# A change to a kernel

A Trainium2 kernel in raw Bass. Each change is traced through the code before it is run; then its result is given, and at the end why.

## The inputs

From the reference program:

~~~python
kernel_name = 'mk_flamingo_gated_d1_seqx_r4_d6c0cb'
~~~

The reference program's inputs, by name, type and shape:

~~~text
x: float32 [8, 256, 256]
ctx_1024: float32 [8, 120, 256]
mask_Bx1xS2_bk0: bool [8, 1, 120]
g_xattn: float32 [1]
g_ffn: float32 [1]
L0_xattn_W_out: float32 [256, 256]
L0_xattn_scale: float32 []
L0_xattn_log_C: float32 []
L0_ffn_W_gate: float32 [256, 8]
L0_ffn_W_in: float32 [8, 256, 1024]
L0_ffn_b_in: float32 [8, 1024]
L0_ffn_W_out: float32 [8, 1024, 256]
L0_ffn_b_out: float32 [8, 256]
~~~

## The kernel

This version passes the check below. Parts that the changes do not touch are left out, as marked.

~~~python
import math
from contextlib import ExitStack
import concourse.bass as bass
from concourse import mybir
def flamingo_layer(nc, x, keys_dram, vals_dram, mask_cols, scalars, wo_t, w_gate, w_in, b_in,
                   w_out, b_out, out):
    f32 = mybir.dt.float32
    f32r = mybir.dt.float32r
    bf16 = mybir.dt.bfloat16
    i32 = mybir.dt.int32
    u32 = mybir.dt.uint32
    u8 = mybir.dt.uint8
    ALU = mybir.AluOpType
    ACT = mybir.ActivationFunctionType
    AX = mybir.AxisListType
    P = 128
    B, S, D = x.shape
    NK = vals_dram.shape[1]
    H = 16
    DH = D // H
    DC = D // P
    ST = S // P
    NT = B * ST
    TOK = B * S
    E = w_gate.shape[1]
    F = w_in.shape[2]
    FC = F // P
    TOPK = 2
    PARTS = ((0, 0), (0, 1), (1, 0))
    EPS = 1e-5
    MASKED = -1e30
    EXP_ROOM = 80.0
    ROWS = 32
    RG = P // ROWS
    PH = ROWS // DH
    SUMS = DC * PH * ST
    CH = H // DC
    AT_START = 18
    SLOT = 256
    SS = SLOT // P
    LEAST = 2
    MAXT = TOPK * TOK // SLOT + LEAST * E
    PAY = D + 4
    PAYS = 3
    NB = TOK // SLOT
    NPAIR = E // 2
    CAP = TOK + 2 * SLOT
    EARLY = 2
    CLOSED = B - 3
    LOADS = [(0, ST), (ST, 2 * ST), (2 * ST, NT // 2), (NT // 2, NT)]
    HP = FC // 2
    slots_dram = nc.dram_tensor("slot_rows", (E * CAP, PAY), f32, kind="Internal").ap()
    with ExitStack() as stack:
        first_half = stack.enter_context(ExitStack())
        def sb(name, shape, dt=f32, until=stack):
            return until.enter_context(nc.sbuf_tensor(name, shape, dt))
        def sem(name):
            return stack.enter_context(nc.semaphore(name))
        def pair_of(make):
            return [make(0), make(1)]
# ... lines 61 to 63 left out
        scal2 = sb("scal2", [P, 4])
# ... lines 65 to 107 left out
        TOTAL = 2 * E - 1
        w_in_raw = pair_of(lambda i: sb(f"w_in_raw{i}", [P, DC, F]))
        w_out_raw = pair_of(lambda i: sb(f"w_out_raw{i}", [P, FC, D]))
        w_in_sb = [sb("w_in_sb0", [P, 2, DC, F], f32r)]
        w_out_sb = [sb("w_out_sb0", [P, 2, FC, D], f32r)]
        b_in_sb = sb("b_in_sb", [P, E, FC])
        b_in_now = pair_of(lambda i: sb(f"b_in_now{i}", [P, FC]))
        warm = sb("warm", [P, 1])
        b_out_sb = sb("b_out_sb", [P, E, D])
        pad = sb("pad", [P, SS, PAY])
        tail = sb("tail", [P, SS, PAY - D])
        second = sb("second", [P, SS])
        wdiff = sb("wdiff", [P, SS])
        wgt = sb("wgt", [P, SS])
        dest_f = sb("dest_f", [P, SS])
# ... lines 123 to 134 left out
        first_half.close()
        w_in_sb.append(sb("w_in_sb1", [P, 2, DC, F], f32r))
        w_out_sb.append(sb("w_out_sb1", [P, 2, FC, D], f32r))
        xs = sb("xs", [P, SS, PAY])
        xs_t = sb("xs_t", [P, 2, DC, SLOT], f32r)
        hid = sb("hid", [P, FC, SLOT])
        hid_parts = sb("hid_parts", [P, 2, FC, SLOT], f32r)
        y_sb = sb("y_sb", [P, SS, D])
        b_wgt = sb("b_wgt", [P, SS, D])
        bank = stack.enter_context(nc.psum_tensor("bank", [P, 8, 512], f32))
        SC = bank[:, 0:4, :]
        TQ = bank[:, 4, :]
        AT = bank[:, 5, :]
        AV = bank[:, 6, :]
        SV = bank[:, 7, 0:P]
        RB = bank[:, 7, :]
        LATE = B - 2
        def rank_bank(b):
            return AV if b == LATE else AT
        def gate_bank(b):
            return rank_bank(b)[:, 0:ST * E].rearrange("p (s e) -> p s e", s=ST)
        HB = [bank[:, i, :] for i in range(HP)]
        XT = bank[:, 4, :]
        YB = [bank[:, 6 + s, :] for s in range(SS)]
        def sems(*names):
            return [sem(n) for n in names]
        x_in = [sem(f"x_in{c}") for c in range(len(LOADS))]
        scal_in, mask_in, wo_in, wg_in, bias_in = sems("scal_in", "mask_in", "wo_in", "wg_in", "bias_in")
# ... lines 163 to 184 left out
        w_in_in = pair_of(lambda i: sem(f"w_in_in{i}"))
        w_out_in = pair_of(lambda i: sem(f"w_out_in{i}"))
        w_in_high, w_out_high, w_split, second_out, gelu_high, gelu_full, hid_low, xs_high = sems(
            "w_in_high", "w_out_high", "w_split", "second_out", "gelu_high", "gelu_full", "hid_low", "xs_high")
        b_in_done, xs_in, xs_free, tx_done, xs_t_done, h_done, y_done, y_sb_done = sems(
            "b_in_done", "xs_in", "xs_free", "tx_done", "xs_t_done", "h_done", "y_done", "y_sb_done")
        meta_step, b_wgt_done, y_sent = sems("meta_step", "b_wgt_done", "y_sent")
        front_out, closed, next_high, next_low = sems("front_out", "closed", "next_high", "next_low")
        x_view = x.rearrange("b (s p) d -> p (b s) d", p=P)
        slots_view = slots_dram.rearrange("(e t s p) w -> e t p s w", e=E, s=SS, p=P)
        sums_view = out[0:TOK, :].rearrange("(t p) d -> p t d", p=P)
        w_in_view = w_in.rearrange("e (c p) f -> e p c f", p=P)
        w_out_view = w_out.rearrange("e (c p) d -> e p c d", p=P)
        def value(eng, v):
            return eng.to_reg(v)
        def sent_by(i, b):
            return 16 * TOPK * ST * ((b + PAYS - 1 - i) // PAYS)
        def later(b, n):
            return type(b) is not int or b >= n
        def end_with_pad(eng, e, done):
            row = eng.value_load(plan[0:1, bass.ds(e + 2 * E, 1)], min_val=0, max_val=(E - 1) * CAP + SLOT + TOK)
            eng.dma_start(slots_dram[bass.ds(row, SLOT), :].rearrange("(s p) w -> p s w", p=P), pad[:, :, :]
                          ).then_inc(done, 16)
        block = stack.enter_context(nc.Block())
        @block.sync
        def _(sp):
            def load_x(c):
                t0, t1 = LOADS[c]
                sp.dma_start(x_all[:, t0:t1, :], x_view[:, t0:t1, :]).then_inc(x_in[c], 16)
            def load_keys(b):
                sp.dma_start(keys_raw[:, b, :, :], keys_dram[b]).then_inc(keys_in[b], 16)
            def load_vals(b):
                sp.dma_start(vals[:, b, :, :], vals_dram[b]).then_inc(vals_in[b], 16)
# ... lines 218 to 231 left out
            load_vals(B - 1)
            sp.wait_ge(pad_done, 2 + SS)
            for e in range(EARLY):
                sp.dma_start(slots_view[e, 0], pad[:, :, :]).then_inc(front_out, 16)
            for e in range(1, E):
                sp.dma_start(slots_view[e, 2], pad[:, :, :]).then_inc(second_out, 16)
            def base_rows(b):
                sp.wait_ge(x2_done, b + 1)
                sp.dma_start(sums_view[:, b * ST:(b + 1) * ST, :], x_all[:, b * ST:(b + 1) * ST, :]).then_inc(base_out, 16)
# ... lines 241 to 245 left out
            sp.wait_ge(xs_free, 1)
            sp.dma_start(xs[:, :, :], slots_view[0, 0]).then_inc(xs_in, 16)
            base_rows(B - 2)
            sp.wait_ge(xs_free, 2)
            sp.dma_start(xs[:, :, :], slots_view[1, 0]).then_inc(xs_in, 16)
            base_rows(B - 1)
            sp.wait_ge(w_split, 1)
            sp.dma_start(w_in_raw[0][:, :, :], w_in_view[2]).then_inc(w_in_in[0], 16)
            sp.dma_start(w_out_raw[0][:, :, :], w_out_view[2]).then_inc(w_out_in[0], 16)
            sp.wait_ge(plan_done, 1)
            end_with_pad(sp, 0, pad_out)
            def all_sent():
                for i in range(PAYS):
                    sp.wait_ge(sent[i], sent_by(i, B))
            def load_slots(e, filled=None):
                first = sp.value_load(plan[0:1, bass.ds(e, 1)], min_val=0, max_val=MAXT)
                count = sp.value_load(plan[0:1, bass.ds(e + 3 * E, 1)], min_val=1, max_val=NB)
                if filled is not None:
                    filled()
                with sp.Fori(0, count) as t:
                    sp.wait_ge(pad_out, e * 16 + 16)
                    sp.wait_ge(xs_free, first + t + 1)
                    sp.dma_start(xs[:, :, :], slots_view[e, t + 1]).then_inc(xs_in, 16)
                return first
            def next_weights(e, i, first):
                sp.wait_ge(w_split, first + 1)
                sp.dma_start(w_in_raw[i][:, :, :], w_in_view[e + 2]).then_inc(w_in_in[i], 16)
                sp.dma_start(w_out_raw[i][:, :, :], w_out_view[e + 2]).then_inc(w_out_in[i], 16)
            def slots_then(e, i, weights=True, more=True, filled=None):
                first = load_slots(e, filled)
                if more:
                    end_with_pad(sp, e + 1, pad_out)
                if weights:
                    next_weights(e, i, first)
            slots_then(0, 0, weights=False, filled=all_sent)
            load_slots(1)
            end_with_pad(sp, 2, pad_out)
            sp.wait_ge(next_low, 2 * DC)
            sp.dma_start(w_in_raw[1][:, :, :], w_in_view[3]).then_inc(w_in_in[1], 16)
            sp.dma_start(w_out_raw[1][:, :, :], w_out_view[3]).then_inc(w_out_in[1], 16)
            with sp.Fori(1, NPAIR - 1) as i:
                slots_then(2 * i, 0)
# ... lines 288 to 295 left out
        def _(pool):
# ... lines 297 to 306 left out
            def rstd(b, mv, ve, done_in, ve_done, r, done_out):
                pool.wait_ge(done_in, b + 1)
                pool.tensor_scalar(ve[:, :], mv[:, :, 1], EPS, None, ALU.add).then_inc(ve_done, 1)
                pool.wait_ge(ve_done, b + 1)
                pool.tensor_tensor(r[:, :], ve[:, :], minus_half[:, :], ALU.pow).then_inc(done_out, 1)
            def choice(b):
                pool.wait_ge(gap_done, b + 1)
                pool.tensor_tensor(egap[:, :], euler[:, :], gap[:, :], ALU.pow).then_inc(egap_done, 1)
            def send(b, between=None, choose_next=False):
                i = b % PAYS
                pool.wait_ge(egap_done, b + 1)
                pool.wait_ge(den_done, 2 * b + 2)
                pool.tensor_scalar(pay[i][:, :, D], den[:, :], scal2[:, 3:4], None, ALU.mult).then_inc(w_done, 1)
                pool.tensor_copy(pay[i][:, :, D + 2], idx[:, 0, :])
                pool.tensor_copy(pay[i][:, :, D + 3], tok_id[:, b * ST:(b + 1) * ST])
# ... lines 322 to 335 left out
            def step(b):
                if 0 <= b - 2:
                    choice(b - 2)
                if 0 <= b - 1 < B:
                    rstd(b - 1, mv2, ve2, mv2_done, ve2_done, rstd2, rstd2_done)
                if 0 <= b - 2:
                    send(b - 2, b + 3 if b + 3 < B else None)
                elif b + 3 < B:
                    rstd(b + 3, mv1, ve1, mv1_done, ve1_done, rstd1, rstd1_done)
# ... lines 345 to 377 left out
            step(1)
            pool.wait_ge(pad_done, 2 + SS)
            pool.dma_start(out[TOK:TOK + SLOT, :].rearrange("(s p) d -> p s d", p=P), pad[:, :, 0:D]
                           ).then_inc(y_sent, 16)
            pool.wait_ge(front_out, 16 * EARLY)
            step(2)
            pool.wait_ge(second_out, 16 * (E - 1))
# ... lines 385 to 402 left out
            def expert(e):
                first = pool.value_load(plan[0:1, bass.ds(e, 1)], min_val=0, max_val=MAXT)
                end = pool.value_load(plan[0:1, bass.ds(e + E, 1)], min_val=1, max_val=MAXT)
                with pool.Fori(first, end) as t:
                    results(t)
# ... lines 408 to 413 left out
        def _(act):
            act.dma_start(scal[:, :], scalars.partition_broadcast(P)).then_inc(scal_in, 16)
            act.dma_start(mask_u8[:, :], mask_cols).then_inc(mask_in, 16)
            act.wait_ge(scal_in, 16)
            act.activation(scal2[:, 2:4], scal[:, 2:4], ACT.Tanh).then_inc(scal_done, 1)
            act.activation(scal2[:, 0:1], scal[:, 0:1], ACT.Copy, scale=float(DH) ** -0.5
                           ).then_inc(scal_done, 1)
            act.activation(scal2[:, 1:2], scal[:, 1:2], ACT.Exp).then_inc(c_done, 1)
            act.wait_ge(scal_done, 2)
            act.wait_ge(c_done, 1)
            def queries(b):
                act.wait_ge(tq_done, b + 1)
                if b >= 2:
                    act.wait_ge(sc_done, (b - 1) * DC)
                act.activation(q_t[b % 2][:, 0, :, :], TQ.rearrange("p (c q) -> p c q", c=DC), ACT.Copy
                               ).then_inc(q_high, 1)
            def keep_values(b):
                act.wait_ge(av_done, 2 * b + 2)
                if b >= 1:
                    act.wait_ge(proj_done, b)
                act.activation(att_t[:, :, :], AV.rearrange("p (c q) -> p c q", c=DC), ACT.Copy).then_inc(av_kept, 1)
            def bounded(b, c):
                if c == 0 and b >= 2:
                    act.wait_ge(av_done, 2 * (b - 1))
                act.wait_ge(sc_done, b * DC + (c + 1))
                act.activation(probs[:, b % 2, c * CH:(c + 1) * CH, :],
                               SC[0:NK, :, :].rearrange("k r (h q) -> k (r h) q", q=S),
                               ACT.Tanh, scale=scal2[0:NK, 0:1]).then_inc(tanh_done, 1)
            def weigh(b, half):
                if b == 0 and half == 0:
                    act.wait_ge(shift_done, 3)
                act.wait_ge(tanh_done, b * DC + (half + 1))
                both = probs[:, b % 2, half * CH:(half + 1) * CH, :]
                act.activation(both, both, ACT.Exp, bias=key_bias[:, b:b + 1], scale=scal2[0:NK, 1:2]
                               ).then_inc(exp_done, 1)
            def xn2_turned(b):
                act.wait_ge(t2_done, b + 1)
                if b >= 1:
                    act.wait_ge(gate_done, b)
                act.activation(xn2_t[:, :, :], TQ.rearrange("p (c q) -> p c q", c=DC), ACT.Copy
                               ).then_inc(xn2_t_done, 1)
            def step(b):
                if b < B:
                    bounded(b, 0)
                if 0 <= b - 2 < B:
                    xn2_turned(b - 2)
                if 0 <= b - 1 < B - 1:
                    keep_values(b - 1)
                if b < B:
                    weigh(b, 0)
                    bounded(b, 1)
                if b + 1 < B:
                    queries(b + 1)
                if b < B:
                    weigh(b, 1)
                if b == B - 1:
                    act.wait_ge(av_done, 2 * (B - 1))
                    act.wait_ge(w_in_in[1], 16)
                    act.activation(w_in_sb[1][:, 0, :, :], w_in_raw[1][:, :, :], ACT.Copy).then_inc(next_high, 1)
                    keep_values(b)
            act.dma_start(wo_sb[:, :, :], wo_t.rearrange("(c p) f -> p c f", p=P)).then_inc(wo_in, 16)
# ... lines 475 to 477 left out
            step(1)
            act.dma_start(b_in_sb[:, :, :], b_in).then_inc(bias_in, 16)
            act.dma_start(w_in_raw[0][:, :, :], w_in_view[0]).then_inc(w_in_in[0], 16)
            step(2)
            act.dma_start(w_out_raw[0][:, :, :], w_out_view[0]).then_inc(w_out_in[0], 16)
            step(3)
            act.dma_start(b_out_sb[:, :, :], b_out.partition_broadcast(P)).then_inc(bias_in, 16)
            step(4)
            step(5)
            act.dma_start(w_in_raw[1][:, :, :], w_in_view[1]).then_inc(w_in_in[1], 16)
            act.dma_start(w_out_raw[1][:, :, :], w_out_view[1]).then_inc(w_out_in[1], 16)
            for b in range(6, B):
                step(b)
            act.wait_ge(w_out_in[1], 16)
            act.activation(w_out_sb[1][:, 0, :, :], w_out_raw[1][:, :, :], ACT.Copy).then_inc(next_high, 1)
            xn2_turned(B - 2)
            act.activation(warm[:, :], scal2[:, 0:1], ACT.Gelu)
            def gelus(i, t, pairs):
                for m in pairs:
                    act.wait_ge(h_done, t * HP + (m + 1))
                    for out, done in ((hid_parts[:, 0], gelu_high), (hid, gelu_full)):
                        for k in range(2):
                            ins = act.activation(out[:, 2 * m + k, :], HB[m][:, k * SLOT:(k + 1) * SLOT],
                                                 ACT.Gelu, bias=b_in_now[i][:, 2 * m + k:2 * m + k + 1])
                        ins.then_inc(done, 1)
            act.wait_ge(b_in_done, EARLY)
            gelus(0, 0, (0,))
            xn2_turned(B - 1)
            gelus(0, 0, (1, 2, 3))
            gelus(1, 1, range(HP))
            def expert(e, i):
                first = act.value_load(plan[0:1, bass.ds(e, 1)], min_val=0, max_val=MAXT)
                end = act.value_load(plan[0:1, bass.ds(e + E, 1)], min_val=1, max_val=MAXT)
                act.wait_ge(b_in_done, e + 1)
                with act.Fori(first, end) as t:
                    gelus(i, t, range(HP))
# ... lines 514 to 518 left out
        def _(dve):
            def rows(b, s):
                return x_all[:, b * ST + s, :]
            def stats(b, bn, mv, bnd, mvd):
                for s in range(ST):
                    ins = dve.bn_stats(bn[:, s, :], rows(b, s))
                ins.then_inc(bnd, 1)
                dve.wait_ge(bnd, b + 1)
                for s in range(ST):
                    ins = dve.bn_aggr(mv[:, s, :], bn[:, s, :])
                ins.then_inc(mvd, 1)
            def stats1(b):
                stats(b, bn1, mv1, bn1_done, mv1_done)
            def norm1(b):
                dve.wait_ge(rstd1_done, b + 1)
                if b >= 1:
                    dve.wait_ge(tq_done, b)
                for s in range(ST):
                    ins = dve.tensor_scalar(xn[:, s, :], rows(b, s), mv1[:, s, 0:1], rstd1[:, s:s + 1],
                                            ALU.subtract, ALU.mult)
                ins.then_inc(xn_done, 1)
            def split_keys(b):
                if b >= 2:
                    dve.wait_ge(sc_done, (b - 1) * DC)
                dve.wait_ge(keys_in[b], 16)
                dve.tensor_copy(keys[b % 2][:, 0, :, :], keys_raw[:, b, :, :]).then_inc(khi_done, 1)
                dve.wait_ge(khi_done, b + 1)
                dve.tensor_tensor(keys[b % 2][:, 1, :, :], keys_raw[:, b, :, :], keys[b % 2][:, 0, :, :], ALU.subtract
                                  ).then_inc(klo_done, 1)
            def low_query(b):
                dve.wait_ge(q_high, b + 1)
                dve.tensor_tensor(q_t[b % 2][:, 1, :, :], TQ.rearrange("p (c q) -> p c q", c=DC), q_t[b % 2][:, 0, :, :],
                                  ALU.subtract).then_inc(q_low, 1)
            def invert(b):
                dve.wait_ge(sums_done, b + 1)
                if b >= 1:
                    dve.wait_ge(rb_done, b)
                dve.reciprocal(inv_sum[:, :], SV).then_inc(inv_done, 1)
            def attend(b):
                dve.wait_ge(av_kept, b + 1)
                dve.wait_ge(rb_done, b + 1)
                dve.tensor_tensor(att_t[:, :, :], att_t[:, :, :], RB.rearrange("p (c q) -> p c q", c=DC), ALU.mult
                                  ).then_inc(att_done, 1)
            def residual(b):
                dve.wait_ge(proj_done, b + 1)
                both = x_all[:, b * ST:(b + 1) * ST, :]
                dve.scalar_tensor_tensor(both, AT.rearrange("p (s d) -> p s d", s=ST), scal2[:, 2:3], both,
                                         ALU.mult, ALU.add).then_inc(x2_done, 1)
                dve.wait_ge(x2_done, b + 1)
                stats(b, bn2, mv2, bn2_done, mv2_done)
            def norm2(b):
                if b >= PAYS:
                    dve.wait_ge(sent[b % PAYS], sent_by(b % PAYS, b))
                dve.wait_ge(rstd2_done, b + 1)
                for s in range(ST):
                    ins = dve.tensor_scalar(pay[b % PAYS][:, s, 0:D], rows(b, s), mv2[:, s, 0:1], rstd2[:, s:s + 1],
                                            ALU.subtract, ALU.mult)
                ins.then_inc(xn2_done, 1)
            def choose(b):
                dve.wait_ge(gate_done, b + 1)
                after = b + 1
                gt = gate_bank(b)
                for s in range(ST):
                    ins = dve.max(top_v[:, s, :], gt[:, s, :])
                ins.then_inc(topv_done, 1)
                dve.wait_ge(topv_done, after)
                for s in range(ST):
                    ins = dve.max_index(top_i[:, s, :], top_v[:, s, :], gt[:, s, :])
                ins.then_inc(topi_done, 1)
                if b >= 1:
                    dve.wait_ge(egap_done, b)
                dve.tensor_tensor(gap[:, :], top_v[:, :, 1], top_v[:, :, 0], ALU.subtract).then_inc(gap_done, 1)
                dve.wait_ge(topi_done, after)
                if b >= 1:
                    dve.wait_ge(pay_done, b)
                dve.tensor_copy(idx[:, :, :].rearrange("p k s -> p s k"), top_i[:, :, 0:TOPK]).then_inc(idx_done, 1)
                dve.wait_ge(idx_done, after)
                dve.tensor_tensor(onehot[:, :, :, :].rearrange("p k s e -> p (k s) e"),
                                  idx[:, :, :].rearrange("p k s -> p (k s)").unsqueeze(2).to_broadcast([P, TOPK * ST, E]),
                                  e_iota[:, :, :], ALU.is_equal).then_inc(onehot_done, 1)
                dve.wait_ge(onehot_done, after)
                dve.tensor_tensor(member[:, :, :], onehot[:, 0, :, :], onehot[:, 1, :, :], ALU.add
                                  ).then_inc(member_done, 1)
            def slots(b):
                i = b % PAYS
                dve.wait_ge(egap_done, b + 1)
                dve.tensor_scalar(den[:, :], egap[:, :], 1.0, None, ALU.add).then_inc(den_done, 1)
                after = b + 1
                dve.wait_ge(rank_done, after)
                if b == CLOSED:
                    dve.wait_ge(closed, 1)
                rk = rank_bank(b)
                in_tile = rk[:, 0:ST * E].rearrange("p (s e) -> p s e", s=ST)
                of_tile = rk[:, ST * E:2 * ST * E].rearrange("p (s e) -> p s e", s=ST)
                dve.tensor_tensor(base[:, 1, :], base[:, 0, :], of_tile[:, 0, :], ALU.add).then_inc(base_done, 1)
                dve.wait_ge(den_done, 2 * b + 1)
                dve.reciprocal(den[:, :], den[:, :]).then_inc(den_done, 1)
                dve.wait_ge(base_done, b + 1)
                dve.tensor_tensor(pos[:, :, :], in_tile, base[:, :, :], ALU.add).then_inc(pos_done, 1)
                dve.wait_ge(pos_done, after)
                dve.tensor_tensor(base[:, 0, :], base[:, 1, :], of_tile[:, 1, :], ALU.add).then_inc(rank_read, 1)
                dve.tensor_tensor(picked[:, :, :, :].rearrange("p k s e -> p k (s e)"),
                                  onehot[:, :, :, :].rearrange("p k s e -> p k (s e)"),
                                  pos[:, :, :].rearrange("p s e -> p (s e)").unsqueeze(1).to_broadcast([P, TOPK, ST * E]),
                                  ALU.mult).then_inc(picked_done, 1)
                dve.wait_ge(picked_done, after)
                dve.tensor_reduce(slot_f[:, :, :].rearrange("p k s -> p (k s)"),
                                  picked[:, :, :, :].rearrange("p k s e -> p (k s) e"), axis=AX.X, op=ALU.add
                                  ).then_inc(slot_done, 1)
                dve.wait_ge(slot_done, after)
                dve.tensor_copy(slot_i[i][:, :, :], slot_f[:, :, :]).then_inc(slots_done, 1)
                if after == CLOSED:
                    dve.wait_ge(rank_read, after)
                    dve.tensor_tensor(base[:, 0, 0:EARLY], base[:, 0, 0:EARLY], first_row[:, 0:EARLY], ALU.max
                                      ).then_inc(closed, 1)
            def b_in_of(e, i):
                dve.tensor_copy(b_in_now[i][:, :], b_in_sb[:, bass.ds(e, 1), :].squeeze(1)).then_inc(b_in_done, 1)
            def first_weights(b):
                if b == 3:
                    dve.wait_ge(w_in_in[0], 16)
                    dve.tensor_copy(w_in_sb[0][:, 0, :, :], w_in_raw[0][:, :, :]).then_inc(w_in_high, 1)
                if b == 4:
                    dve.wait_ge(w_out_in[0], 16)
                    dve.tensor_copy(w_out_sb[0][:, 0, :, :], w_out_raw[0][:, :, :]).then_inc(w_out_high, 1)
                    dve.wait_ge(w_in_high, 1)
                if b in (5, 6):
                    c = b - 5
                    dve.tensor_tensor(w_in_sb[0][:, 1, c, :], w_in_raw[0][:, c, :], w_in_sb[0][:, 0, c, :], ALU.subtract)
                if b == 7:
                    dve.wait_ge(bias_in, 32)
                    for e in range(EARLY):
                        b_in_of(e, e)
                    dve.wait_ge(w_out_high, 1)
                    for c in range(2):
                        half = slice(c * HP, (c + 1) * HP)
                        ins = dve.tensor_tensor(w_out_sb[0][:, 1, half, :], w_out_raw[0][:, half, :],
                                                w_out_sb[0][:, 0, half, :], ALU.subtract)
                    ins.then_inc(w_split, 1)
            def half_of_w_in(i, c):
                return [w[:, bass.ds(c, 1), :].squeeze(1) for w in (w_in_raw[i], w_in_sb[i][:, 0, :, :], w_in_sb[i][:, 1, :, :])]
            def half_of_w_out(i, c):
                return [w[:, bass.ds(c * HP, HP), :] for w in (w_out_raw[i], w_out_sb[i][:, 0, :, :], w_out_sb[i][:, 1, :, :])]
            def high_w_in(i, c, n, t):
                raw, high, _ = half_of_w_in(i, c)
                dve.wait_ge(w_in_in[i], n * 16 + 16)
                dve.tensor_copy(high, raw)
            def low_w_in(i, c, t):
                raw, high, low = half_of_w_in(i, c)
                dve.wait_ge(hid_low, t * HP + 1)
                dve.tensor_tensor(low, raw, high, ALU.subtract)
            def high_w_out(i, c, n, t):
                raw, high, _ = half_of_w_out(i, c)
                dve.wait_ge(w_out_in[i], n * 16 + 16)
                dve.tensor_copy(high, raw)
            def low_w_out(i, c, t):
                raw, high, low = half_of_w_out(i, c)
                dve.wait_ge(hid_low, t * HP + 2)
                dve.tensor_tensor(low, raw, high, ALU.subtract).then_inc(w_split, 1)
            dve.wait_ge(x_in[0], 16)
            stats1(0)
# ... lines 679 to 697 left out
            def step(b):
                if 0 <= b - 1 < B:
                    invert(b - 1)
                if b + 1 < B:
                    split_keys(b + 1)
                if 0 <= b - 1 < B:
                    attend(b - 1)
                if 0 <= b - 2:
                    choose(b - 2)
                if b + 2 < B:
                    norm1(b + 2)
                if b + 1 < B:
                    low_query(b + 1)
                first_weights(b)
                if 0 <= b - 1 < B:
                    residual(b - 1)
                if 0 <= b - 2:
                    slots(b - 2)
                if b == B - 1:
                    invert(b)
                if 0 <= b - 1 < B:
                    norm2(b - 1)
                if b + 3 < B:
                    stats1(b + 3)
# ... lines 722 to 729 left out
            def link(ins):
                count[0] += 1
                ins.then_inc(route_step, 1)
                dve.wait_ge(route_step, count[0])
# ... lines 734 to 746 left out
            def turned(t, between=None):
                dve.wait_ge(tx_done, t + 1)
                turned_x = (XT if later(t, 1) else HB[HP - 1]).rearrange("p (c q) -> p c q", c=DC)
                dve.tensor_copy(xs_t[:, 0, :, :], turned_x).then_inc(xs_high, 1)
                if between is not None:
                    attend(between)
                dve.wait_ge(xs_high, t + 1)
                dve.tensor_tensor(xs_t[:, 1, :, :], turned_x, xs_t[:, 0, :, :], ALU.subtract).then_inc(xs_t_done, 1)
            def keep_tail(t):
                if later(t, 1):
                    dve.wait_ge(meta_step, 5 * t)
                dve.tensor_copy(tail[:, :, :], xs[:, :, D:PAY]).then_inc(xs_free, 1)
            def meta(e, t):
                dve.wait_ge(xs_free, t + 2)
                dve.tensor_scalar(second[:, :], tail[:, :, 2], e_iota[:, 0, bass.ds(e, 1)], None, ALU.not_equal
                                  ).then_inc(meta_step, 1)
                dve.tensor_tensor(wdiff[:, :], tail[:, :, 1], tail[:, :, 0], ALU.subtract).then_inc(meta_step, 1)
                dve.wait_ge(meta_step, 5 * t + 2)
                dve.tensor_tensor(wdiff[:, :], wdiff[:, :], second[:, :], ALU.mult).then_inc(meta_step, 1)
                dve.tensor_copy(dest_f[:, :], tail[:, :, 3]).then_inc(meta_step, 1)
                dve.wait_ge(meta_step, 5 * t + 4)
                dve.tensor_tensor(wgt[:, :], wdiff[:, :], tail[:, :, 0], ALU.add).then_inc(meta_step, 1)
            def low(m, t):
                dve.wait_ge(gelu_full, t * HP + (m + 1))
                dve.tensor_tensor(hid_parts[:, 1, 2 * m:2 * m + 2, :], hid[:, 2 * m:2 * m + 2, :],
                                  hid_parts[:, 0, 2 * m:2 * m + 2, :], ALU.subtract).then_inc(hid_low, 1)
            def weigh_bias(e, t):
                dve.wait_ge(meta_step, 5 * t + 5)
                if later(t, 1):
                    dve.wait_ge(y_sb_done, t * SS + 1)
                for s in range(SS):
                    ins = dve.tensor_scalar(b_wgt[:, s, :], b_out_sb[:, bass.ds(e, 1), :].squeeze(1),
                                            wgt[:, s:s + 1], None, ALU.mult)
                ins.then_inc(b_wgt_done, 1)
            def rows_out(t, splits=False):
                dve.wait_ge(y_sent, t * (16 * SS) + 16)
                ins = dve.tensor_copy(dest_i[:, :], dest_f[:, :])
                if not splits:
                    ins.then_inc(w_split, 1)
                dve.wait_ge(b_wgt_done, t + 1)
                for s in range(SS):
                    dve.wait_ge(y_done, t * SS + (s + 1))
                    dve.scalar_tensor_tensor(y_sb[:, s, :], YB[s][:, 0:D], wgt[:, s:s + 1], b_wgt[:, s, :],
                                             ALU.mult, ALU.add).then_inc(y_sb_done, 1)
            def low_next_w_in(c):
                if c == 0:
                    dve.wait_ge(next_high, 1)
                dve.tensor_tensor(w_in_sb[1][:, 1, c, :], w_in_raw[1][:, c, :], w_in_sb[1][:, 0, c, :], ALU.subtract
                                  ).then_inc(next_low, 1)
            def low_next_w_out(c):
                if c == 0:
                    dve.wait_ge(next_high, 2)
                half = slice(c * HP, (c + 1) * HP)
                dve.tensor_tensor(w_out_sb[1][:, 1, half, :], w_out_raw[1][:, half, :], w_out_sb[1][:, 0, half, :],
                                  ALU.subtract).then_inc(next_low, 1)
            last = B - 1
            turned(0, between=last)
            keep_tail(0)
            low_next_w_in(0)
            residual(last)
            choose(last - 1)
            norm2(last)
            slots(last - 1)
            low(0, 0)
            meta(0, 0)
            choose(last)
            low(1, 0)
            low_next_w_in(1)
            slots(last)
            low(2, 0)
            low(3, 0)
            turned(1)
            keep_tail(1)
            weigh_bias(0, 0)
            make_plan()
            rows_out(0)
            meta(1, 1)
            for c in range(2):
                low_next_w_out(c)
            weigh_bias(1, 1)
            for m in range(HP):
                low(m, 1)
            turned(2)
            keep_tail(2)
            rows_out(1)
            def expert(e, i, n, more=True):
                first = dve.value_load(plan[0:1, bass.ds(e, 1)], min_val=0, max_val=MAXT)
                end = dve.value_load(plan[0:1, bass.ds(e + E, 1)], min_val=1, max_val=MAXT)
                if more:
                    b_in_of(e + 1, 1 - i)
                n_next = n + 1 if i else n
                with dve.Fori(first, end) as t:
                    half = (t - first) % 2
                    meta(e, t)
                    weigh_bias(e, t)
                    if more:
                        high_w_in(1 - i, half, n_next, t)
                    low(0, t)
                    if more:
                        low_w_in(1 - i, half, t)
                        high_w_out(1 - i, half, n_next, t)
                    for m in range(1, HP):
                        low(m, t)
                    turned(t + 1)
                    if more:
                        low_w_out(1 - i, half, t)
                    keep_tail(t + 1)
                    rows_out(t, more)
# ... lines 855 to 859 left out
            total = dve.value_load(plan[0:1, TOTAL:TOTAL + 1], min_val=E, max_val=MAXT)
            dve.wait_ge(y_sent, total * (16 * SS) + 16)
            dve.memset(wgt[:, :], 0.0)
        @block.tensor
        def _(pe):
            def turn(dst, src):
                for s in range(ST):
                    for c in range(DC):
                        ins = pe.transpose(dst[:, c * S + s * P:c * S + (s + 1) * P], src[:, s, c * P:(c + 1) * P],
                                           ident[:, :])
                return ins
            def turn_queries(b):
                pe.wait_ge(xn_done, b + 1)
                if b >= 3:
                    pe.wait_ge(xn2_t_done, b - 2)
                elif b >= 1:
                    pe.wait_ge(q_low, b)
                turn(TQ, xn).then_inc(tq_done, 1)
# ... lines 878 to 916 left out
            def spread(b):
                pe.wait_ge(inv_done, b + 1)
                if b == 0:
                    pe.wait_ge(sel_done, DC * ST)
                for c in range(DC):
                    for s in range(ST):
                        ins = pe.matmul(RB[:, c * S + s * P:c * S + (s + 1) * P], sel[:, c, s, :], inv_sum[:, :],
                                        start=True, stop=True)
                ins.then_inc(rb_done, 1)
            def project(b):
                pe.wait_ge(att_done, b + 1)
                if b == B - 1:
                    pe.wait_ge(rank_read, LATE)
                elif b >= 1:
                    pe.wait_ge(topi_done, b)
                for s in range(ST):
                    for c in range(DC):
                        ins = pe.matmul(AT[:, s * D:(s + 1) * D], att_t[:, c, s * P:(s + 1) * P], wo_sb[:, c, :],
                                        start=(c == 0), stop=(c == DC - 1))
                ins.then_inc(proj_done, 1)
            def turn_xn2(b):
                pe.wait_ge(xn2_done, b + 1)
                pe.wait_ge(q_low, min(b + 3, B))
                if b >= 1:
                    pe.wait_ge(xn2_t_done, b)
                turn(TQ, pay[b % PAYS]).then_inc(t2_done, 1)
            def gate(b):
                pe.wait_ge(xn2_t_done, b + 1)
                if b == LATE:
                    pe.wait_ge(av_kept, B)
                else:
                    pe.wait_ge(x2_done, b + 1)
                    if 1 <= b < LATE:
                        pe.wait_ge(rank_read, b)
                gt = gate_bank(b)
                for s in range(ST):
                    for c in range(DC):
                        ins = pe.matmul(gt[:, s, :], xn2_t[:, c, s * P:(s + 1) * P], wg_sb[:, c, :],
                                        start=(c == 0), stop=(c == DC - 1))
                ins.then_inc(gate_done, 1)
            def rank(b):
                pe.wait_ge(member_done, b + 1)
                if b < LATE:
                    pe.wait_ge(x2_done, b + 2)
                rk = rank_bank(b)
                flat = member[:, :, :].rearrange("p s e -> p (s e)")
                pe.matmul(rk[:, 0:ST * E], tri[:, :], flat, start=True, stop=True)
                pe.matmul(rk[:, ST * E:2 * ST * E], all_ones[:, :], flat, start=True, stop=True).then_inc(rank_done, 1)
            def step(b):
                if b < B:
                    scores(b, 1)
                if 0 <= b - 1 < B:
                    spread(b - 1)
                if 0 <= b - 2:
                    gate(b - 2)
                if b + 1 < B:
                    turn_queries(b + 1)
                if 0 <= b - 1 < B:
                    project(b - 1)
                if b < B:
                    values(b, 0)
                if b + 1 < B:
                    scores(b + 1, 0)
                if 0 <= b - 2:
                    rank(b - 2)
                if b < B:
                    values(b, 1)
                if 0 <= b - 1 < B:
                    turn_xn2(b - 1)
            def keep_busy(n):
                for _ in range(n):
                    pe.matmul(AT[:, 0:P], ident[:, :], ident[:, :], start=True, stop=True)
# ... lines 989 to 993 left out
            pe.wait_ge(wo_in, 16)
            step(1)
            pe.wait_ge(wg_in, 16)
            pe.wait_ge(consts_done, 1)
            for b in range(2, B - 1):
                step(b)
            def turn_slots(t):
                pe.wait_ge(xs_in, (t + 1) * 16)
                turn(XT if later(t, 1) else HB[HP - 1], xs).then_inc(tx_done, 1)
            def first_product(i, t, ms):
                for m in ms:
                    for c in range(DC):
                        for w_part, x_part in PARTS:
                            ins = pe.matmul(HB[m // 2][:, (m % 2) * SLOT:(m % 2 + 1) * SLOT],
                                            w_in_sb[i][:, w_part, c, m * P:(m + 1) * P], xs_t[:, x_part, c, :],
                                            start=(c == 0 and (w_part, x_part) == PARTS[0]),
                                            stop=(c == DC - 1 and (w_part, x_part) == PARTS[-1]))
                    if m % 2:
                        ins.then_inc(h_done, 1)
            def high_rows(i, t, s, ms):
                if ms[0] == 0:
                    pe.wait_ge(y_sb_done, t * SS + s if later(t, 1) else 1)
                for m in ms:
                    if m % 2 == 0 and s == 0:
                        pe.wait_ge(gelu_high, t * HP + (m // 2 + 1))
                    for w_part in range(2):
                        pe.matmul(YB[s][:, 0:D], hid_parts[:, 0, m, s * P:(s + 1) * P],
                                  w_out_sb[i][:, w_part, m, :], start=(m == 0 and w_part == 0), stop=False)
            def low_rows(i, t, s):
                for m in range(FC):
                    if m % 2 == 0 and s == 0:
                        pe.wait_ge(hid_low, t * HP + (m // 2 + 1))
                    ins = pe.matmul(YB[s][:, 0:D], hid_parts[:, 1, m, s * P:(s + 1) * P],
                                    w_out_sb[i][:, 0, m, :], start=False, stop=(m == FC - 1))
                ins.then_inc(y_done, 1)
            def second_product(i, t, turn_next=None):
                high_rows(i, t, 0, range(FC))
                high_rows(i, t, 1, range(HP))
                low_rows(i, t, 0)
                if turn_next is not None:
                    turn_slots(turn_next)
                high_rows(i, t, 1, range(HP, FC))
                low_rows(i, t, 1)
# ... lines 1037 to 1044 left out
            pe.wait_ge(tanh_done, B * DC)
            turn_slots(0)
            spread(last)
            turn_xn2(last - 1)
            project(last)
            gate(last - 1)
            pe.wait_ge(w_split, 1)
            pe.wait_ge(xs_t_done, 1)
            first_product(0, 0, (0, 1, 2))
            rank(last - 1)
            first_product(0, 0, (3,))
            turn_xn2(last)
            first_product(0, 0, (4,))
            gate(last)
            first_product(0, 0, (5, 6))
            rank(last)
            first_product(0, 0, (7,))
            pe.wait_ge(xn2_t_done, B)
            turn_slots(1)
            pe.wait_ge(rank_read, LATE + 1)
            second_product(0, 0)
            pe.wait_ge(xs_t_done, 2)
            pe.wait_ge(next_low, DC)
            first_product(1, 1, range(FC))
            pe.wait_ge(next_low, 2 * DC)
            second_product(1, 1, turn_next=2)
            def expert(e, first):
                i = e % 2
                end = pe.value_load(plan[0:1, E + e:E + e + 1], min_val=1, max_val=MAXT)
                pe.wait_ge(plan_done, 1)
                with pe.Fori(first, end) as t:
                    if e >= 2:
                        pe.wait_ge(w_split, first + 1)
                    pe.wait_ge(xs_t_done, t + 1)
                    first_product(i, t, range(FC))
                    turn_slots(t + 1)
                    second_product(i, t)
                return end
            pe.wait_ge(plan_done, 1)
            first = EARLY
            for e in range(E):
                first = expert(e, first)
_OUT = (8, 256, 256)
_PAD_ROWS = 256
def kernel(**inputs):
# ... lines 1090 to 1120 left out
    aps = {n: nc.dram_tensor(n, v.shape, mybir.dt.from_np(v.dtype), kind="ExternalInput").ap()
           for n, v in laid_out.items()}
    rows = _OUT[0] * _OUT[1]
    out = nc.dram_tensor("out", (rows + _PAD_ROWS, _OUT[2]), mybir.dt.float32, kind="ExternalOutput").ap()
# ... lines 1125 to 1128 left out
~~~

## The check

Each version is built for the chip and then run in the instruction-level simulator with its race detector on. The run must end, and the outputs must be finite and agree with the reference within bounds. A version can fail by a data race, a semaphore race, a deadlock, NaN or inf, wrong values, a read of memory that it has not written, or a refusal by the build. The simulator fills memory that was never written with NaN and refuses most reads of bytes that still belong to an earlier tile.

## Change 1, to the kernel above

~~~diff
--- before.py
+++ after.py
@@ -113,6 +113,7 @@
         b_in_sb = sb("b_in_sb", [P, E, FC])
         b_in_now = pair_of(lambda i: sb(f"b_in_now{i}", [P, FC]))
         warm = sb("warm", [P, 1])
+        warm_v = sb("warm_v", [P, 2])
         b_out_sb = sb("b_out_sb", [P, E, D])
         pad = sb("pad", [P, SS, PAY])
         tail = sb("tail", [P, SS, PAY - D])
@@ -138,6 +139,7 @@
         xs = sb("xs", [P, SS, PAY])
         xs_t = sb("xs_t", [P, 2, DC, SLOT], f32r)
         hid = sb("hid", [P, FC, SLOT])
+        xs_full = sb("xs_full", [P, DC, SLOT])
         hid_parts = sb("hid_parts", [P, 2, FC, SLOT], f32r)
         y_sb = sb("y_sb", [P, SS, D])
         b_wgt = sb("b_wgt", [P, SS, D])
@@ -189,6 +191,7 @@
         b_in_done, xs_in, xs_free, tx_done, xs_t_done, h_done, y_done, y_sb_done = sems(
             "b_in_done", "xs_in", "xs_free", "tx_done", "xs_t_done", "h_done", "y_done", "y_sb_done")
         meta_step, b_wgt_done, y_sent = sems("meta_step", "b_wgt_done", "y_sent")
+        first_split = sem("first_split")
         front_out, closed, next_high, next_low = sems("front_out", "closed", "next_high", "next_low")
         x_view = x.rearrange("b (s p) d -> p (b s) d", p=P)
         slots_view = slots_dram.rearrange("(e t s p) w -> e t p s w", e=E, s=SS, p=P)
@@ -249,7 +252,7 @@
             sp.wait_ge(xs_free, 2)
             sp.dma_start(xs[:, :, :], slots_view[1, 0]).then_inc(xs_in, 16)
             base_rows(B - 1)
-            sp.wait_ge(w_split, 1)
+            sp.wait_ge(first_split, 2)
             sp.dma_start(w_in_raw[0][:, :, :], w_in_view[2]).then_inc(w_in_in[0], 16)
             sp.dma_start(w_out_raw[0][:, :, :], w_out_view[2]).then_inc(w_out_in[0], 16)
             sp.wait_ge(plan_done, 1)
@@ -500,10 +503,20 @@
                             ins = act.activation(out[:, 2 * m + k, :], HB[m][:, k * SLOT:(k + 1) * SLOT],
                                                  ACT.Gelu, bias=b_in_now[i][:, 2 * m + k:2 * m + k + 1])
                         ins.then_inc(done, 1)
+            def full_gelus(pairs):
+                for m in pairs:
+                    act.wait_ge(h_done, m + 1)
+                    for k in range(2):
+                        ins = act.activation(hid[:, 2 * m + k, :], HB[m][:, k * SLOT:(k + 1) * SLOT],
+                                             ACT.Gelu, bias=b_in_now[0][:, 2 * m + k:2 * m + k + 1])
+                    ins.then_inc(gelu_full, 1)
             act.wait_ge(b_in_done, EARLY)
-            gelus(0, 0, (0,))
+            full_gelus((0,))
             xn2_turned(B - 1)
-            gelus(0, 0, (1, 2, 3))
+            full_gelus((1, 2, 3))
+            act.activation(w_in_sb[0][:, 0, :, :], w_in_raw[0][:, :, :], ACT.Copy).then_inc(w_in_high, 1)
+            act.activation(w_out_sb[0][:, 0, :, :], w_out_raw[0][:, :, :], ACT.Copy).then_inc(w_out_high, 1)
+            act.activation(warm[:, :], scal2[:, 0:1], ACT.Copy).then_inc(gelu_high, HP)
             gelus(1, 1, range(HP))
             def expert(e, i):
                 first = act.value_load(plan[0:1, bass.ds(e, 1)], min_val=0, max_val=MAXT)
@@ -633,27 +646,22 @@
                                       ).then_inc(closed, 1)
             def b_in_of(e, i):
                 dve.tensor_copy(b_in_now[i][:, :], b_in_sb[:, bass.ds(e, 1), :].squeeze(1)).then_inc(b_in_done, 1)
-            def first_weights(b):
-                if b == 3:
-                    dve.wait_ge(w_in_in[0], 16)
-                    dve.tensor_copy(w_in_sb[0][:, 0, :, :], w_in_raw[0][:, :, :]).then_inc(w_in_high, 1)
-                if b == 4:
-                    dve.wait_ge(w_out_in[0], 16)
-                    dve.tensor_copy(w_out_sb[0][:, 0, :, :], w_out_raw[0][:, :, :]).then_inc(w_out_high, 1)
-                    dve.wait_ge(w_in_high, 1)
-                if b in (5, 6):
-                    c = b - 5
-                    dve.tensor_tensor(w_in_sb[0][:, 1, c, :], w_in_raw[0][:, c, :], w_in_sb[0][:, 0, c, :], ALU.subtract)
-                if b == 7:
-                    dve.wait_ge(bias_in, 32)
-                    for e in range(EARLY):
-                        b_in_of(e, e)
-                    dve.wait_ge(w_out_high, 1)
-                    for c in range(2):
-                        half = slice(c * HP, (c + 1) * HP)
-                        ins = dve.tensor_tensor(w_out_sb[0][:, 1, half, :], w_out_raw[0][:, half, :],
-                                                w_out_sb[0][:, 0, half, :], ALU.subtract)
-                    ins.then_inc(w_split, 1)
+            def first_biases():
+                dve.wait_ge(bias_in, 32)
+                for e in range(EARLY):
+                    b_in_of(e, e)
+            def low_first_w_in(c):
+                dve.wait_ge(w_in_high, 1)
+                ins = dve.tensor_tensor(w_in_sb[0][:, 1, c, :], w_in_raw[0][:, c, :], w_in_sb[0][:, 0, c, :], ALU.subtract)
+                if c == 1:
+                    ins.then_inc(first_split, 1)
+            def low_first_w_out(c):
+                dve.wait_ge(w_out_high, 1)
+                half = slice(c * HP, (c + 1) * HP)
+                ins = dve.tensor_tensor(w_out_sb[0][:, 1, half, :], w_out_raw[0][:, half, :],
+                                        w_out_sb[0][:, 0, half, :], ALU.subtract)
+                if c == 1:
+                    ins.then_inc(first_split, 1)
             def half_of_w_in(i, c):
                 return [w[:, bass.ds(c, 1), :].squeeze(1) for w in (w_in_raw[i], w_in_sb[i][:, 0, :, :], w_in_sb[i][:, 1, :, :])]
             def half_of_w_out(i, c):
@@ -708,7 +716,8 @@
                     norm1(b + 2)
                 if b + 1 < B:
                     low_query(b + 1)
-                first_weights(b)
+                if b == B - 1:
+                    first_biases()
                 if 0 <= b - 1 < B:
                     residual(b - 1)
                 if 0 <= b - 2:
@@ -750,7 +759,7 @@
                 dve.tensor_copy(xs_t[:, 0, :, :], turned_x).then_inc(xs_high, 1)
                 if between is not None:
                     attend(between)
-                dve.wait_ge(xs_high, t + 1)
+                dve.wait_ge(xs_high, t)
                 dve.tensor_tensor(xs_t[:, 1, :, :], turned_x, xs_t[:, 0, :, :], ALU.subtract).then_inc(xs_t_done, 1)
             def keep_tail(t):
                 if later(t, 1):
@@ -800,21 +809,21 @@
                 dve.tensor_tensor(w_out_sb[1][:, 1, half, :], w_out_raw[1][:, half, :], w_out_sb[1][:, 0, half, :],
                                   ALU.subtract).then_inc(next_low, 1)
             last = B - 1
-            turned(0, between=last)
+            dve.wait_ge(tx_done, 1)
+            dve.tensor_copy(xs_full[:, :, :], HB[HP - 1].rearrange("p (c q) -> p c q", c=DC)).then_inc(xs_t_done, 1)
+            attend(last)
             keep_tail(0)
             low_next_w_in(0)
             residual(last)
             choose(last - 1)
             norm2(last)
             slots(last - 1)
-            low(0, 0)
             meta(0, 0)
+            dve.memset(warm_v[:, 0:1], 0.0).then_inc(hid_low, HP)
+            dve.memset(warm_v[:, 1:2], 0.0).then_inc(w_split, 1)
             choose(last)
-            low(1, 0)
             low_next_w_in(1)
             slots(last)
-            low(2, 0)
-            low(3, 0)
             turned(1)
             keep_tail(1)
             weigh_bias(0, 0)
@@ -824,11 +833,15 @@
             for c in range(2):
                 low_next_w_out(c)
             weigh_bias(1, 1)
+            for c in range(2):
+                low_first_w_in(c)
             for m in range(HP):
                 low(m, 1)
             turned(2)
             keep_tail(2)
             rows_out(1)
+            for c in range(2):
+                low_first_w_out(c)
             def expert(e, i, n, more=True):
                 first = dve.value_load(plan[0:1, bass.ds(e, 1)], min_val=0, max_val=MAXT)
                 end = dve.value_load(plan[0:1, bass.ds(e + E, 1)], min_val=1, max_val=MAXT)
@@ -997,6 +1010,22 @@
             pe.wait_ge(consts_done, 1)
             for b in range(2, B - 1):
                 step(b)
+            def full_first_product(ms):
+                for m in ms:
+                    for c in range(DC):
+                        ins = pe.matmul(HB[m // 2][:, (m % 2) * SLOT:(m % 2 + 1) * SLOT],
+                                        w_in_raw[0][:, c, m * P:(m + 1) * P], xs_full[:, c, :],
+                                        start=(c == 0), stop=(c == DC - 1))
+                    if m % 2:
+                        ins.then_inc(h_done, 1)
+            def full_second_product():
+                for s in range(SS):
+                    for m in range(FC):
+                        if m % 2 == 0 and s == 0:
+                            pe.wait_ge(gelu_full, m // 2 + 1)
+                        ins = pe.matmul(YB[s][:, 0:D], hid[:, m, s * P:(s + 1) * P], w_out_raw[0][:, m, :],
+                                        start=(m == 0), stop=(m == FC - 1))
+                    ins.then_inc(y_done, 1)
             def turn_slots(t):
                 pe.wait_ge(xs_in, (t + 1) * 16)
                 turn(XT if later(t, 1) else HB[HP - 1], xs).then_inc(tx_done, 1)
@@ -1048,21 +1077,22 @@
             turn_xn2(last - 1)
             project(last)
             gate(last - 1)
-            pe.wait_ge(w_split, 1)
+            pe.wait_ge(w_in_in[0], 16)
+            pe.wait_ge(w_out_in[0], 16)
             pe.wait_ge(xs_t_done, 1)
-            first_product(0, 0, (0, 1, 2))
+            full_first_product((0, 1, 2))
             rank(last - 1)
-            first_product(0, 0, (3,))
+            full_first_product((3,))
             turn_xn2(last)
-            first_product(0, 0, (4,))
+            full_first_product((4,))
             gate(last)
-            first_product(0, 0, (5, 6))
+            full_first_product((5, 6))
             rank(last)
-            first_product(0, 0, (7,))
+            full_first_product((7,))
             pe.wait_ge(xn2_t_done, B)
             turn_slots(1)
             pe.wait_ge(rank_read, LATE + 1)
-            second_product(0, 0)
+            full_second_product()
             pe.wait_ge(xs_t_done, 2)
             pe.wait_ge(next_low, DC)
             first_product(1, 1, range(FC))
@@ -1075,9 +1105,13 @@
                 with pe.Fori(first, end) as t:
                     if e >= 2:
                         pe.wait_ge(w_split, first + 1)
+                    if e == 0:
+                        pe.wait_ge(first_split, 1)
                     pe.wait_ge(xs_t_done, t + 1)
                     first_product(i, t, range(FC))
                     turn_slots(t + 1)
+                    if e == 0:
+                        pe.wait_ge(first_split, 2)
                     second_product(i, t)
                 return end
             pe.wait_ge(plan_done, 1)
~~~

### Trace

1. Inventory of the diff, in order.
 - New SBUF: `warm_v` [P,2], and `xs_full` [P,DC,SLOT] placed between `hid` and `hid_parts`.
 - New semaphore `first_split`.
 - SP: `sp.wait_ge(w_split, 1)` becomes `sp.wait_ge(first_split, 2)`, ahead of the load of `w_in_view[2]`.
 - ACT: `full_gelus` writes `hid` only. Then come two Copy activations into `w_in_sb[0]` and `w_out_sb[0]`, and a `warm` write that raises `gelu_high` by HP.
 - DVE: `first_weights` is replaced by `first_biases`, `low_first_w_in` and `low_first_w_out`. The wait in `turned` becomes `xs_high >= t`. `turned(0, ...)` becomes a copy to `xs_full` plus `attend(last)`. The calls `low(m,0)` go, and two memsets raise `hid_low` by HP and `w_split` by 1. The low halves are split around `turned(2)` and `rows_out(1)`.
 - PE: `full_first_product` and `full_second_product` run on the raw fp32 weights. Expert 0 waits for `first_split` 1 and 2.

2. Sizes. `_OUT` gives B=8, S=256, D=256, so DC=2, ST=2 and SS=2. `first_product` runs over 8 pieces, so FC=8 and HP=4. `xs_full` takes 2*256*4 = 2048 bytes per partition and `warm_v` 8 bytes. The full total cannot be formed because lines 65 to 107 are left out. Growth is small.

3. Operands. `full_first_product` multiplies `w_in_raw[0]` (f32) by `xs_full` (f32), with 256 output columns per group and `start` on c==0. Two m share a bank, but each group closes before the next opens, so the bits cleared by the next `start` cost nothing. `hid` against `w_out_raw[0]` is also f32 on both sides. `hid` has K = 128 partitions and 128 columns, which is legal.

4. `xs_full` before its first read: does PE see it written? DVE waits `tx_done >= 1`, copies HB[3], and raises `xs_t_done` to 1. PE waits `xs_t_done, 1` before the first product and before it overwrites HB[3]. `turned(1)` later brings `xs_t_done` to 2, as `pe.wait_ge(xs_t_done, 2)` needs.

5. `xs_high`: no increment happens for tile 0 any more. In `turned(1)` the copy makes it 1 and the wait asks 1; in `turned(2)` it is 2 and the wait asks 2. An expert's `turned(t+1)` stays in step. The off-by-one is deliberate and exact.

6. Counters for tile 0.
 - `h_done` reaches 4 from the odd m.
 - `gelu_full` reaches 4 from `full_gelus`. `gelu_high` reaches 4 from the `warm` activation, and `gelus(1,1)` goes on to 8.
 - `hid_low` is 4 after the memset, and `low(0,1)` gives 5, the value `low_rows(1,1,0)` waits for.
 - `y_done` reaches 2. `w_split` is 1, then 2 after `rows_out(0)` and 3 after `rows_out(1)`, the old values.

 The architecture notes in the Trainium skill give compute semaphores as stepping by 1. Here a step of 4 stands on a compute instruction; nothing printed shows whether the builder objects. This leaves a small open risk of a refusal.

7. Could `hid` be overwritten while `full_second_product` reads it? `gelus(1,1)` waits `h_done >= 5`, raised by `first_product(1,1)`, which stands after the second product on PE. The Trainium skill (TensorE page) states that matmuls complete in program order, so the reads are over. HB[m] is safe too: PE passes `gelu_full` 4 before `first_product(1,1)` writes those banks.

8. `warm` is now written twice on ACT. The second write follows `h_done >= 4`. PE reaches that after `gate(last)`, which waits `xn2_t_done >= B`, raised by ACT's `xn2_turned(B - 1)` after the first `warm` write. That orders the pair.

9. ACT reads `w_in_raw[0]` and `w_out_raw[0]` without a DMA wait of its own. PE waits `w_in_in[0]` and `w_out_in[0]` at 16 before any `h_done`, and ACT waits on `h_done`, so the data has landed. The split on DVE waits `w_in_high` and `w_out_high`. Expert 0 on PE waits `first_split` 1 before `first_product` and 2 before `second_product`.

10. Reload of `w_in_raw[0]` by SP: `first_split` = 2 comes after `rows_out(1)`, so after `y_done` and both low halves. No reader remains, and safety of the data holds. The question left is whether SP may sit there that long.

11. SP's list around the wait, with `xs_in` values:
 - `wait xs_free 1`, load `slots_view[0, 0]`: `xs_in` = 16.
 - `wait xs_free 2`, load `slots_view[1, 0]`: `xs_in` = 32.
 - `base_rows(B - 1)`.
 - `sp.wait_ge(first_split, 2)`.
 - The two weight loads, `plan_done`, `end_with_pad(sp, 0, pad_out)`.
 - `slots_then(0, 0, ...)`: `load_slots(0)` at t=0 waits `xs_free, first + 0 + 1` = 3 and issues the third `xs` load, `xs_in` = 48.

12. DVE's list after `weigh_bias(1, 1)`: `low_first_w_in(0)` and `(1)`, leaving `first_split` = 1; `low(0..3, 1)`; `turned(2)`; `keep_tail(2)`; `rows_out(1)`; `low_first_w_out(0)` and `(1)`, the second giving `first_split` = 2. `turned(2)` opens with `dve.wait_ge(tx_done, 3)`.

13. PE's list: `second_product(1, 1, turn_next=2)` runs `turn_slots(2)`, which opens with `pe.wait_ge(xs_in, (2 + 1) * 16)`, that is 48. `tx_done` becomes 3 only after it.

14. Joined up: SP waits for `first_split` 2, which DVE gives after `tx_done` 3. PE gives that after `xs_in` 48, and SP issues that load only after its own wait. The cycle closes.

15. Could another line supply `xs_in` 48? The printed loads answer `xs_free` 1, 2 and 3, the last with `first` = EARLY = 2, matching tiles 0, 1 and 2. An extra load hidden in lines 241 to 245 would stand before the `xs_free, 1` load and shift every tile. Before the change the wait was `w_split, 1`, met at DVE step 7, long before `turned(2)`. The other `first_split` increment is in `low_first_w_in` and gives only 1.

16. Remaining places: `first_biases` keeps `b_in_done` at 2 before `full_gelus`. The aliasing of `xs_full` with first-half buffers depends on lines left out. Its write follows `tx_done`, so it follows all earlier PE reads.

17. Weighing: the cycle SP, DVE, PE, SP does not depend on timing and stops every schedule at tile 2. No certain fault was found before it; the increment of 4 is only a slight doubt. The forecast is a deadlock: SP stuck at `first_split` 2, PE at `xs_in` 48, DVE at `tx_done` 3.

Verdict before the run: it deadlocks (chance of passing: 3 in 100).

### Result

The version deadlocked.

~~~text
DeadlockException: Deadlock detected!
simulate(): machine quiescent with 48 timeline(s) still parked — deadlock:
  core 0 I-107: parked on SemWait { wait: SyncWait { sync_type: semaphore, id: 211, ant_name: Some("first_split"), wait_mode: sem_ge_imm, wait_value: Some(2), wait_reg: None }, receive_overhead_ns: 0 }
  core 0 I-1154: parked on SemWait { wait: SyncWait { sync_type: semaphore, id: 205, ant_name: Some("h_done"), wait_mode: sem_ge_reg, wait_value: None, wait_reg: Some("Activation_tmp_1151") }, receive_overhead_ns: 8 }
  core 0 I-1854: parked on SemWait { wait: SyncWait { sync_type: semaphore, id: 203, ant_name: Some("tx_done"), wait_mode: sem_ge_imm, wait_value: Some(3), wait_reg: None }, receive_overhead_ns: 7 }
[cut]
~~~

## Trying a fix

Steps 11 to 14 found this: I-107 is SP at `first_split` 2, and I-1854 is DVE at `tx_done` 3 in `turned(2)`. The `xs_in` 48 link comes from the code; the message is cut. The `low_first_w_out` calls must precede `turned(2)`.

~~~diff
--- before.py
+++ after.py
@@ -836,4 +836,6 @@
             for c in range(2):
                 low_first_w_in(c)
+            for c in range(2):
+                low_first_w_out(c)
             for m in range(HP):
                 low(m, 1)
@@ -841,6 +843,4 @@
             keep_tail(2)
             rows_out(1)
-            for c in range(2):
-                low_first_w_out(c)
             def expert(e, i, n, more=True):
                 first = dve.value_load(plan[0:1, bass.ds(e, 1)], min_val=0, max_val=MAXT)
~~~

`first_split` 2 now needs only `w_in_high` and `w_out_high`, which ACT gives before `gelus(1, 1)`. `rows_out(0)` has already waited for `y_done` 2, so PE has finished with both raw buffers before SP reloads them. No count or space total changes. The remaining risk is a fault the deadlock hid, in the expert loops or in how `xs_full` shares space with buffers whose lines are left out; it looks modest. Chance of passing: 85 in 100.

The patched version passed the check.

The run confirms that the patch cures the fault, and the diff shows that it undoes no part of the change; it was not run on a chip. "`first_split` 2 now needs only `w_in_high` and `w_out_high`" is false: DVE must first pass `rows_out(0)` and `low_next_w_out`, among others. Given up: the low half of `w_out_sb[0]` now stands ahead of `low(m, 1)` and `turned(2)`. "The `low_first_w_out` calls must precede `turned(2)`" is too strong. By the printed code, moving SP's wait, together with the two weight loads that it guards, behind `load_slots(0)` would also open the cycle. It rests partly on left-out lines.

## Why change 1 failed

The deciding rule comes from the code: SP's stream stops at an unmet wait, here one that depends on SP's own later load. Before the change the wait asked for `w_split` 1, which `first_weights(7)` gave without any slot load that SP still had to issue. The Trainium skill's page on debugging hangs lists unsatisfiable waits as a cause, so a chip would hang too (not run).

The trace in hindsight. The forecast was right, and by the real cause. Steps 11 to 14 decided it, and they hold. The passing run bears them out: only the place of the two `low_first_w_out` calls changed.

Step 11's third load at `xs_free` 3 takes `first` = 2 from a plan whose values are not all shown, though PE's `first = EARLY` supports it. Steps 2 and 16 rested partly on left-out lines. The patched version keeps the lines in doubt, so its pass settles in the build and the simulator the doubts about space, aliasing of `xs_full` and step 6's `then_inc(gelu_high, HP)`; it proves nothing for a run on the chip.

To carry over. When a change makes one engine's stream wait for a later event of another engine, list what that stream still has to issue after the wait, and check that the event does not depend on any of it.
